# A change to a kernel

A Trainium2 kernel in raw Bass. Each change is traced through the code before it is run; then its result is given, and at the end why.

## The inputs

From the reference program:

~~~python
kernel_name = 'mk_gnn_preln_d1_gnn_r8_2f9736'
~~~

The reference program's inputs, by name, type and shape:

~~~text
x: float32 [6250, 160]
src: int32 [206250]
dst: int32 [206250]
edge_attr_10: float32 [206250, 10]
edge_attr_4: float32 [206250, 4]
node_vec1: float32 [6250, 1]
L0_gnn_W_si0: float32 [64, 64]
L0_gnn_W_si1: float32 [32, 32]
L0_gnn_W_l1_0: float32 [64, 64]
L0_gnn_W_l1_1: float32 [32, 32]
L0_gnn_W_l2_00: float32 [64, 64]
L0_gnn_W_l2_10: float32 [32, 64]
L0_gnn_W_l2_01: float32 [64, 32]
L0_gnn_W_l2_11: float32 [32, 32]
L0_gnn_W_fc1: float32 [10, 100]
L0_gnn_W_fc2: float32 [100, 192]
~~~

## The kernel

This version passes the check below. Parts that the changes do not touch are left out, as marked.

~~~python
import numpy as np
import concourse.bass as bass
from concourse import mybir
from contextlib import ExitStack
P = 128
N = 6250
E = 206250
MUL0, MUL1 = 64, 32
C = MUL0 + 3 * MUL1
N_BASIS, N_RADIAL = 10, 100
NW = 2 * MUL0 + 2 * MUL1
BLOCKS = -(-N // P)
CHUNK = 7
CHUNKS = BLOCKS // CHUNK
assert CHUNKS % 2
STORES = CHUNKS + 1
Z = MUL0 + 2 * MUL1
assert Z == P
UNITS = [(0, 2), (2, 4), (4, 6), (6, CHUNK)]
# ... lines 20 to 26 stand in the diff
assert len(AHEAD_UNITS) == NU
assert NU % 2 == 0
assert CHUNKS * CHUNK == BLOCKS
NP = BLOCKS * P
ROWS = BLOCKS + AHEAD
T = 4
W = 32
V = 5
G = 4
HALF = 2
TURNS = -(-E // (P * T * G))
GROUPS = TURNS * G
TILES = GROUPS * T
EDGE_GROUPS = -(-E // (P * T))
LEFT = EDGE_GROUPS - (TURNS - 1) * G
# ... lines 42 to 57 stand in the diff
EPS = 1e-5
K_RADIAL = float(np.sqrt(2.0) / np.sqrt(N_BASIS))
K_SUM = float(0.5 / np.sqrt(16.0) / np.sqrt(MUL0 + MUL1) / np.sqrt(N_RADIAL))
K_DOT = float(1.0 / np.sqrt(3.0))
F32 = mybir.dt.float32
I32 = mybir.dt.int32
ALU = mybir.AluOpType
ACT = mybir.ActivationFunctionType
AX = mybir.AxisListType
def gnn_layer(nc, x, x_a, src, dst, radial, attr, avec, w_lin, w_lin_z, w_self, w_self_z, w_last, wf1, wf2, out):
    ctx = ExitStack()
    with ctx:
        def sb(name, shape, dt=F32):
            return ctx.enter_context(nc.sbuf_tensor(name, shape, dt))
        def sem(name):
            return ctx.enter_context(nc.semaphore(name))
        table = nc.dram_tensor("table", (NP, C), F32).ap()
        sums_d = nc.dram_tensor("sums_d", (ND, 4 * P), F32).ap()
        acc = sb("acc", [P, 4, NA])
        xres = sb("xres", [P, BLOCKS, C])
        a_sb = sb("a_sb", [P, BLOCKS])
        dst_i = sb("dst_i", [P, TILES], I32)
        dst_rel = sb("dst_rel", [P, TILES])
        iota_i = sb("iota_i", [P, W], I32)
# ... lines 82 to 89 stand in the diff
        wself = sb("wself", [P, P])
        wselfz = sb("wselfz", [P, MUL1])
        w_fc1 = sb("w_fc1", [N_BASIS, N_RADIAL])
        w_fc2 = sb("w_fc2", [N_RADIAL, NW])
        w_out = sb("w_out", [P, 4, C])
        stats = sb("stats", [P, AHEAD_CHUNK, 6])
        mean_var = sb("mean_var", [P, AHEAD_CHUNK, 2])
        eps = sb("eps", [P, 1])
        std = sb("std", [P, AHEAD_CHUNK])
# ... lines 99 to 101 left out
        hid = sb("hid", [P, CHUNK, C])
        hid_t = sb("hid_t", [P, 2, 2, 2 * P])
        idx = sb("idx", [P, 2, HALF * T], I32)
# ... lines 105 to 111 stand in the diff
        hot = sb("hot", [P, 2, T, V, W])
# ... lines 113 to 122 stand in the diff
        same, same_before, dst_bc = (spare[:, n * P:(n + 1) * P] for n in range(3))
        lower = sb("lower", [P, P])
        dst_col = sb("dst_col", [P, 1])
        repeats = sb("repeats", [P, 1])
        trash_i = sb("trash_i", [P, 1], I32)
        trash = sb("trash", [P, 1])
        away = sb("away", [P, 1])
        idx_sum = sb("idx_sum", [P, 1], I32)
# ... lines 131 to 133 left out
        ps_h = ps("ps_h", [P, 2, 512])
        ps_w = ps("ps_w", [P, 2, T, 256])
        ps_s = ps("ps_s", [P, 2, 512])
        sp_passed, dve_passed, pool_passed = sem("sp_passed"), sem("dve_passed"), sem("pool_passed")
        ld_x = [sem(f"ld_x{p}") for p in range(2)]
        ld_dst = sem("ld_dst")
        ld_a = sem("ld_a")
        ld_w = sem("ld_w")
        ld_wnode = sem("ld_wnode")
# ... lines 143 to 148 stand in the diff
        flag_sum = sem("flag_sum")
        flag_set = sem("flag_set")
        order_step = sem("order_step")
        w_scaled = sem("w_scaled")
        w_end_scaled = sem("w_end_scaled")
# ... lines 154 to 168 left out
        gathered = [sem(f"gathered{j}") for j in range(G)]
# ... lines 170 to 176 left out
        msg_done = sem("msg_done")
        win_done = sem("win_done")
        acc_done = sem("acc_done")
        g_zeroed, g_free, g_loaded, g_rows, g_fc1, g_relu, g_fc2 = (
            sem("g_" + n) for n in ("zeroed", "free", "loaded", "rows", "fc1", "relu", "fc2"))
# ... lines 182 to 190 left out
        out_v = out.rearrange("(b p) c -> p b c", p=P)
        base_ps = ps_w[:, 0, 2:4, :].rearrange("p a c -> p (a c)")
        flag_ps = ps_w[0:1, 1, 3, 0:1]
# ... lines 194 to 211 stand in the diff
                windowed()
        block = ctx.enter_context(nc.Block())
        @block.sync
        def _(sp):
            def load_x(c):
                if c >= 2:
                    sp.wait_ge(ld_x[c % 2], 16 * (c // 2))
                    sp.sem_inc(sp_passed, 1)
                at = slice(c * CHUNK, (c + 1) * CHUNK)
                sp.dma_start(xres[:, at, :], x_v[:, at, :]).then_inc(ld_x[c % 2], 16)
            for c in range(CHUNKS):
                load_x(c)
            def load_half(i, c, first):
                k = i * 2 + c
                if not first:
                    sp.wait_ge(fc1_done, (k - 1) * HALF)
                    sp.sem_inc(sp_passed, 1)
                sp.dma_start(rad[:, c, :], radial[:, bass.ds(k * HALF * GE, HALF * GE)]).then_inc(ld_rad[c], 16)
                if not first:
                    for j in range(HALF * c, HALF * c + HALF):
# ... lines 232 to 238 stand in the diff
                    sp.sem_inc(sp_passed, 1)
                sp.dma_start(attr_sb[:, c, :, :], attr[:, bass.ds(k * HALF * T, HALF * T), :]).then_inc(ld_attr[c], 16)
            for c in range(2):
                load_half(0, c, True)
            def store_table(c, stores, parity, lo, hi):
                sp.wait_ge(l_done, c * NU + NU)
                sp.sem_inc(sp_passed, 1)
                if stores is not None:
                    sp.wait_ge(table_out, stores * 16)
                sp.dma_start(table_v[:, bass.ds(c * CHUNK + lo, hi - lo), :], l_st[:, parity, lo:hi, :]).then_inc(table_out, 16)
            store_table(0, None, 0, 0, CHUNK)
            store_table(1, 1, 1, 0, CHUNK)
# ... lines 251 to 253 left out
            for units, (lo, hi) in enumerate(UNITS):
                sp.wait_ge(l_done, (CHUNKS - 1) * NU + units + 1)
                sp.sem_inc(sp_passed, 1)
                sp.dma_start(table_v[:, (CHUNKS - 1) * CHUNK + lo:(CHUNKS - 1) * CHUNK + hi, :],
                             l_st[:, (CHUNKS - 1) % 2, lo:hi, :]).then_inc(table_end, 16)
            def store_out(c, lo, hi):
                sp.wait_ge(fin_done, c * CHUNK + hi)
                sp.sem_inc(sp_passed, 1)
                at = bass.ds(c * CHUNK + lo, hi - lo)
                sp.dma_start(out_v[:, at, :], xres[:, at, :]).then_inc(stored, 16)
            def store_rest(begin):
                with sp.Fori(begin, CHUNKS - 1) as c:
                    store_out(c, 0, CHUNK)
                store_out(CHUNKS - 1, 0, CHUNK - 1)
                store_out(CHUNKS - 1, CHUNK - 1, CHUNK)
            def store_block(b):
                sp.wait_ge(fin_done, b + 1)
                sp.sem_inc(sp_passed, 1)
                at = bass.ds(b, 1)
                sp.dma_start(out_v[:, at, :], xres[:, at, :]).then_inc(stored, 16)
            def windowed():
                for c in range(2):
                    load_half(1, c, False)
                def pair(k):
# ... lines 278 to 286 stand in the diff
                    load_half(TURNS - 1, c, False)
                for b in range(IN_LOOP - 1, BLOCKS):
                    store_block(b)
                sp.wait_ge(stored, 16 * BLOCKS)
            def general():
                for loaded in (*ld_rad, *ld_idx, *ld_attr):
                    sp.wait_ge(loaded, 16)
                sp.wait_ge(zeroed, 1)
                with sp.Fori(0, ND // P) as b:
                    sp.dma_start(sums_d[bass.ds(b * P, P), :], acc[:, 0, 0:4 * P]).then_inc(g_zeroed, 16)
                with sp.Fori(0, GROUPS) as g:
                    sp.wait_ge(g_free, g + 1)
                    sp.sem_inc(sp_passed, 1)
                    sp.dma_start(rad[:, 0, 0:GE], radial[:, bass.ds(g * GE, GE)]).then_inc(g_loaded, 16)
                    sp.dma_start(idx[:, 0, 0:T], src[:, bass.ds(g * T, T)]).then_inc(g_loaded, 16)
                    sp.dma_start(attr_sb[:, 0, 0:T, :], attr[:, bass.ds(g * T, T), :]).then_inc(g_loaded, 16)
                sp.wait_ge(g_turn, TILES + 1)
                with sp.Fori(0, BLOCKS) as b:
                    sp.wait_ge(g_block_free, b + 1)
                    sp.sem_inc(sp_passed, 1)
                    sp.dma_start(rows_in, sums_d[bass.ds(b * P, P), :]).then_inc(g_block_in, 16)
# ... lines 308 to 311 left out
        def _(pool):
            nc.gpsimd.memset(ident[:, :], 0.0).then_inc(consts, 1)
            nc.gpsimd.memset(ones[:, :], 1.0).then_inc(consts, 1)
            nc.gpsimd.memset(eps[:, :], EPS).then_inc(consts, 1)
            nc.gpsimd.iota(iota_i[:, :], pattern=[[1, W]], base=0, channel_multiplier=0).then_inc(consts, 1)
            pool.wait_ge(consts, 4)
            nc.gpsimd.affine_select(out=ident[:, :], in_=ident[:, :], compare_op=ALU.not_equal, fill=1.0, base=0,
                                    pattern=[[-1, P]], channel_multiplier=1).then_inc(consts, 1)
            nc.gpsimd.tensor_copy(iota_w[:, :], iota_i[:, :]).then_inc(consts, 1)
            nc.gpsimd.affine_select(out=lower[:, :], in_=ones[:, :], compare_op=ALU.is_gt, fill=0.0, base=0,
# ... lines 322 to 354 stand in the diff
            def gather_group(i, j, first, landed):
                if j % HALF == 0 or (isinstance(i, int) and i * G + j - 1 in AHEAD_GROUPS):
                    pool.wait_ge(ld_idx[j // HALF], i * 16 + 16)
                if not first:
                    pool.wait_ge(msg_done, (i * G + j - G + 1) * 4)
                    pool.sem_inc(pool_passed, 1)
                for t in range(T):
                    col = (j % HALF) * T + t
                    nc.gpsimd.indirect_dma_start(
                        out=y[:, j, t, :], out_offset=None, in_=table,
                        in_offset=bass.IndirectOffsetOnAxis(ap=idx[:, j // HALF, col:col + 1], axis=0),
# ... lines 366 to 378 left out
            def general():
                table_stored()
                pool.wait_ge(g_zeroed, 16 * (ND // P))
                pool.sem_inc(g_turn, 1)
                with pool.Fori(0, GROUPS) as g:
                    pool.wait_ge(g_loaded, g * 48 + 48)
                    pool.sem_inc(pool_passed, 1)
                    for t in range(T):
                        nc.gpsimd.indirect_dma_start(
                            out=y[:, 0, t, :], out_offset=None, in_=table,
                            in_offset=bass.IndirectOffsetOnAxis(ap=idx[:, 0, t:t + 1], axis=0),
                        ).then_inc(g_rows, 16)
                    for t in range(T):
                        n = g * T + t
                        pool.wait_ge(g_taken, n + 1)
                        pool.sem_inc(pool_passed, 1)
# ... lines 395 to 399 left out
                        pool.sem_inc(g_turn, 1)
            by_path(pool, windowed, general)
        @block.scalar
        def _(act):
# ... lines 404 to 406 left out
            act.dma_start(dst_i[:, :], dst).then_inc(ld_dst, 16)
            for n, g in enumerate(AHEAD_GROUPS):
                act.dma_start(ahead_idx[:, n * T:(n + 1) * T], src[:, g * T:(g + 1) * T]).then_inc(ld_ahead, 16)
# ... lines 410 to 414 left out
            act.wait_ge(consts, 3)
            def deviation(c, n, first=False):
                act.wait_ge(aggr_done, c + 1)
                if not first:
                    act.wait_ge(rstd_done, c)
                nc.scalar.activation(std[:, 0:n], mean_var[:, 0:n, 1], ACT.Sqrt, bias=eps[:, :], scale=1.0).then_inc(std_done, 1)
            def normalize(b, n):
# ... lines 422 to 430 stand in the diff
                    lo, hi = units[u]
                    act.wait_ge(tr_done, c * NU + u + 1)
                    nc.scalar.activation(hid_t[:, u % 2, 0:hi - lo, :], ps_h[:, u % 2, 0:(hi - lo) * 2 * P].rearrange("p (b k) -> p b k", k=2 * P),
                                         ACT.Copy).then_inc(hidt_done, 1)
                for u in range(NU):
                    if u < NU - 1:
                        for b in range(*units[u + 1]):
# ... lines 438 to 451 stand in the diff
            nc.scalar.activation(early[:, :], eps[:, :], ACT.Sqrt)
            deviation(0, CHUNK, True)
            act.wait_ge(norm_done, 1)
            for b in range(*UNITS[0]):
                normalize(b, b)
            with act.Fori(0, CHUNKS - 1) as c:
                chunk(c, UNITS, UNITS)
            chunk(CHUNKS - 1, UNITS, AHEAD_UNITS)
            for c in range(CHUNKS, NODE_CHUNKS):
                chunk(c, AHEAD_UNITS, AHEAD_UNITS if c < NODE_CHUNKS - 1 else None)
            def relu(g, s, first):
# ... lines 463 to 465 left out
                nc.scalar.activation(hr[:, s, :], ps_h[0:N_RADIAL, s, 0:GE], ACT.Relu, scale=K_RADIAL).then_inc(relu_done, 1)
            def move_block(b, n, bank):
                act.wait_ge(tr_done, b + (NODE_UNITS + 1))
# ... lines 469 to 478 stand in the diff
                            move_block(k - LAG, 0, 1)
# ... lines 480 to 489 stand in the diff
                for n, b in enumerate(range(IN_LOOP, BLOCKS)):
                    normalize(b, n)
                    move_block(b, n, n)
                act.wait_ge(acc_done, 4 * (TURNS - 1) * G)
                act.wait_ge(fin_mm, IN_LOOP)
                copy_block(IN_LOOP)
                act.wait_ge(acc_done, 4 * EDGE_GROUPS)
                act.wait_ge(fin_mm, IN_LOOP + 1)
                copy_block(IN_LOOP + 1)
            def general():
                with act.Fori(0, GROUPS) as g:
                    act.wait_ge(g_fc1, g + 1)
                    nc.scalar.activation(hr[:, 0, :], ps_h[0:N_RADIAL, 0, 0:GE], ACT.Relu, scale=K_RADIAL).then_inc(g_relu, 1)
                act.wait_ge(g_block_free, BLOCKS + 1)
# ... lines 504 to 513 left out
        def _(dve):
            def statistics(c, some):
                if c < CHUNKS:
                    dve.wait_ge(ld_x[c % 2], 16 * (c // 2) + 16)
                else:
                    dve.wait_ge(ahead_rows[c - CHUNKS], 16 * AHEAD_CHUNK)
# ... lines 520 to 526 stand in the diff
                if c > 0:
                    dve.wait_ge(norm_done, c)
                for b in range(chunk_size(c)):
                    ins = nc.vector.bn_aggr(mean_var[:, b, :], stats[:, b, :])
                ins.then_inc(aggr_done, 1)
            def normalizers(c):
                dve.wait_ge(std_done, c + 1)
                n = chunk_size(c)
                at = slice(first_of(c), first_of(c) + n)
                nc.vector.reciprocal(rstd[:, at], std[:, 0:n]).then_inc(rstd_done, 1)
                dve.wait_ge(rstd_done, c + 1)
                nc.vector.scalar_tensor_tensor(shift[:, at], mean_var[:, 0:n, 0], -1.0, rstd[:, at], ALU.mult, ALU.mult).then_inc(norm_done, 1)
            def take(c, u):
                if 2 <= c < CHUNKS and u == 0:
                    dve.wait_ge(table_out, c * 16 - 16)
                lo, hi = units_of(c)[u]
                dve.wait_ge(node_mm, c * NU + u + 1)
# ... lines 544 to 551 stand in the diff
            aggregate(0)
            dve.wait_ge(ld_wnode, 32)
            for part, scale in ((wl[:, 0:MUL0], MUL0 ** -0.5), (wl[:, MUL0:P], MUL1 ** -0.5), (wlz[:, :], MUL1 ** -0.5)):
                nc.vector.tensor_scalar(part, part, float(scale), None, ALU.mult).then_inc(w_scaled, 1)
            normalizers(0)
            statistics(1, range(CHUNK))
            aggregate(1)
            dve.wait_ge(ld_a, 16)
            def distances():
                dve.wait_ge(base_bc, 1)
                dve.wait_ge(dst_step, 2)
                by_group = dst_rel[:, :].rearrange("p (g t) -> p g t", t=T)
# ... lines 564 to 581 stand in the diff
            def chunk(c, between):
                for u in range(NU):
                    if u == 0 and c + 2 < NODE_CHUNKS:
                        statistics(c + 2, range(0, 4))
                    if u == 1 and c + 1 < NODE_CHUNKS:
                        normalizers(c + 1)
                    if u == 2 and c + 2 < NODE_CHUNKS:
                        statistics(c + 2, range(4, chunk_size(c + 2)))
                    if u == 3 and c + 2 < NODE_CHUNKS:
                        aggregate(c + 2)
                    take(c, u)
                    if u in between:
                        between[u]()
            chunk(0, {})
            chunk(1, {0: distances})
            chunk(2, {0: farthest})
            chunk(3, {0: nearest})
            chunk(4, {0: lowest})
            chunk(5, {})
# ... lines 601 to 607 stand in the diff
            def edge_dots(j, rows, lo=0, hi=T):
                nc.vector.tensor_tensor(dots[:, lo:hi, :, :], vectors(rows, lo, hi),
                                        attr_of(j, 1, 4, lo, hi).unsqueeze(3).to_broadcast([P, hi - lo, 3, MUL1]),
                                        ALU.mult).then_inc(dots_done, 1)
            def sum_dots(lo=0, hi=T):
                nc.vector.tensor_reduce(dot[:, lo:hi, :], dots[:, lo:hi, :, :].rearrange("p t d u -> p t u d"), AX.X, ALU.add).then_inc(dot_done, 1)
            def vectors(rows, lo, hi):
                return rows[:, lo:hi, MUL0:C].rearrange("p t (d u) -> p t d u", d=3)
            def scalar_products(rows, s, lo=0, hi=T):
                nc.vector.tensor_tensor(msg[:, s, lo:hi, 0:2 * MUL0].rearrange("p t (k u) -> p t k u", k=2),
                                        ps_w[:, s, lo:hi, 0:2 * MUL0].rearrange("p t (k u) -> p t k u", k=2),
                                        rows[:, lo:hi, 0:MUL0].unsqueeze(2).to_broadcast([P, hi - lo, 2, MUL0]), ALU.mult).then_inc(msg_done, 1)
            def vector_products(rows, s, lo=0, hi=T):
                nc.vector.tensor_tensor(msg[:, s, lo:hi, 2 * MUL0:M - MUL1].rearrange("p t (d u) -> p t d u", d=3),
                                        ps_w[:, s, lo:hi, 2 * MUL0:NW - MUL1].unsqueeze(2).to_broadcast([P, hi - lo, 3, MUL1]),
                                        vectors(rows, lo, hi), ALU.mult).then_inc(msg_done, 1)
            def dot_products(s, lo=0, hi=T):
                nc.vector.tensor_tensor(msg[:, s, lo:hi, M - MUL1:M], ps_w[:, s, lo:hi, NW - MUL1:NW], dot[:, lo:hi, :], ALU.mult).then_inc(msg_done, 1)
            def which(g, s):
                nc.vector.tensor_tensor(hot[:, s, :, 0, :], iota_w[:, :].unsqueeze(1).to_broadcast([P, T, W]),
                                        dst_rel[:, bass.ds(g * T, T)].unsqueeze(2).to_broadcast([P, T, W]),
                                        ALU.is_equal).then_inc(hot_done, 1)
            def weigh(g, j, s):
                dve.wait_ge(hot_done, g + 1)
                nc.vector.tensor_tensor(hot[:, s, :, 1:V, :], hot[:, s, :, 0:1, :].to_broadcast([P, T, 4, W]),
                                        attr_of(j, 0, 4).unsqueeze(3).to_broadcast([P, T, 4, W]), ALU.mult).then_inc(msg_done, 1)
            def messages(i, j):
                g, s = i * G + j, j % 2
                if j % HALF == 0:
# ... lines 637 to 644 stand in the diff
                    rows = y[:, j, :, :]
                    dve.wait_ge(gathered[j], landed_of(i, j) * (16 * T) + 16 * T)
                    edge_dots(j, rows)
# ... lines 648 to 651 left out
                scalar_products(rows, s)
                vector_products(rows, s)
# ... lines 654 to 672 left out
            def finish(b, frm):
                xr = xres[:, bass.ds(b, 1), :].rearrange("p b c -> p (b c)")
                nc.vector.scalar_tensor_tensor(xr, frm, a_sb[:, bass.ds(b, 1)], xr, ALU.mult, ALU.add).then_inc(fin_done, 1)
            def accumulate(g, s, base, first, block=None):
# ... lines 677 to 682 left out
                for rows, slots, cols in ((slice(0, MUL0), slice(0, 1), slice(0, W)),
                                          (slice(MUL0, P), slice(0, 3), slice(W, 4 * W)),
                                          (slice(0, 3 * MUL1), slice(3, 4), slice(5 * W, 6 * W)),
                                          (slice(3 * MUL1, P), slice(3, 4), slice(4 * W, 5 * W))):
                    to = acc[rows, slots, bass.ds(base, W)]
                    nc.vector.tensor_tensor(to, to, p[rows, cols].rearrange("p (v n) -> p v n", n=W), ALU.add).then_inc(acc_done, 1)
            def base_of(g):
                return dve.value_load(dst_i[0:1, bass.ds(g * T, 1)], min_val=0, max_val=N - 1)
            def windowed():
                def pair(k, first, last_of_block):
                    for j in range(2 * G):
                        g = k * (2 * G) + j
                        messages(k * 2 + j // G, j % G)
# ... lines 696 to 704 stand in the diff
                    if j < LEFT - 1:
                        messages(TURNS - 1, j)
                    else:
                        last_messages()
                    accumulate(g - 1, (g - 1) % 2, base_of(g - 1), False)
                dve.wait_ge(fin_mm, IN_LOOP + 1)
                finish(IN_LOOP, last_products(IN_LOOP))
                accumulate(EDGE_GROUPS - 1, (EDGE_GROUPS - 1) % 2, base_of(EDGE_GROUPS - 1), False)
                dve.wait_ge(fin_mm, BLOCKS)
                finish(IN_LOOP + 1, last_products(IN_LOOP + 1))
            def general():
                nc.vector.memset(full, 0.0)
                dve.sem_inc(g_free, 1)
                with dve.Fori(0, GROUPS) as g:
# ... lines 719 to 728 left out
                    for t in range(T):
# ... lines 730 to 732 left out
                        nc.vector.tensor_copy(dst_bc, dst_col[:, :].to_broadcast([P, P])).then_inc(g_col, 1)
# ... lines 734 to 744 left out
                        dve.sem_inc(g_full, 1)
# ... lines 746 to 757 left out
                        dve.sem_inc(g_taken, 1)
                    dve.sem_inc(g_free, 1)
                dve.sem_inc(g_block_free, 1)
                with dve.Fori(0, BLOCKS) as b:
                    dve.wait_ge(g_block_turned, b + 1)
                    nc.vector.tensor_copy(acc[:, :, bass.ds(b * P, P)], ps_w[:, 0, :, 0:P]).then_inc(g_block_free, 1)
                with dve.Fori(0, BLOCKS) as b:
                    dve.wait_ge(fin_mm, b + 1)
                    finish(b, ps_w[:, 0, 0, 0:C])
# ... lines 767 to 773 stand in the diff
                if not first:
                    pe.wait_ge(hidt_done, c * NU + u - 1)
                for n, b in enumerate(range(lo, hi)):
                    nc.tensor.transpose(ps_h[:, u % 2, n * 2 * P:n * 2 * P + P], hid[:, b, 0:P], ident[:, :])
                    ins = nc.tensor.transpose(ps_h[:, u % 2, n * 2 * P + P:(n + 1) * 2 * P], hid[:, b, C - P:C], ident[:, :])
                ins.then_inc(tr_done, 1)
            def turn_ahead(c, u):
                lo, hi = AHEAD_UNITS[u]
# ... lines 782 to 790 stand in the diff
                    lo, hi = units[u]
                    pe.wait_ge(hidt_done, c * NU + u + 1)
                    if u >= 2 or not first:
                        pe.wait_ge(l_done, c * NU + u - 1)
                    for n in range(hi - lo):
                        nc.tensor.matmul(ps_w[:, u % 2, n, 0:P], hid_t[:, u % 2, n, 0:P], wl[:, :], start=True, stop=True)
                        ins = nc.tensor.matmul(ps_w[:, u % 2, n, P:C], hid_t[:, u % 2, n, P:2 * P], wlz[:, :], start=True, stop=True)
                    ins.then_inc(node_mm, 1)
                for u in range(NU):
                    if u < NU - 1 and units is UNITS:
                        turn(c, u + 1, first and u == 0)
                    elif u < NU - 1:
                        turn_ahead(c, u + 1)
                    elif following is UNITS:
                        turn(c + 1, 0)
                    elif following is AHEAD_UNITS:
                        turn_ahead(c + 1, 0)
                    if first and u == 0:
                        pe.wait_ge(w_scaled, 3)
# ... lines 810 to 820 stand in the diff
            with pe.Fori(1, CHUNKS - 1) as c:
                chunk(c, UNITS, UNITS)
            chunk(CHUNKS - 1, UNITS, AHEAD_UNITS, last=True)
            for c in range(CHUNKS, NODE_CHUNKS):
                chunk(c, AHEAD_UNITS, AHEAD_UNITS if c < NODE_CHUNKS - 1 else None)
            pe.wait_ge(w_end_scaled, 6)
            def fc1(i, j):
                if j % HALF == 0:
                    pe.wait_ge(ld_rad[j // HALF], i * 16 + 16)
                nc.tensor.matmul(ps_h[0:N_RADIAL, j % 2, 0:GE], w_fc1[:, :], rad[:, j // HALF, (j % HALF) * GE:(j % HALF + 1) * GE],
                                 start=True, stop=True).then_inc(fc1_done, 1)
            def fc2(g, s):
                pe.wait_ge(relu_done, g + 1)
                for t in range(T):
                    ins = nc.tensor.matmul(ps_w[:, s, t, 0:NW], hr[:, s, t * P:(t + 1) * P], w_fc2[:, :], start=True, stop=True)
                ins.then_inc(fc2_done, 1)
            def turn_block(b, n, bank):
                pe.wait_ge(hid_done, b + (ROWS + 1))
                nc.tensor.transpose(ps_h[:, bank, 0:P], hid[:, n, 0:P], ident[:, :])
                nc.tensor.transpose(ps_h[:, bank, P:2 * P], hid[:, n, C - P:C], ident[:, :]).then_inc(tr_done, 1)
            def last_linear(b, n, o):
# ... lines 842 to 844 left out
                for d in (1, 2):
                    at = slice(MUL0 + MUL1 * d, MUL0 + MUL1 * (d + 1))
                    nc.tensor.matmul(o[:, at], fin_in[:, d, :], w_out[:, d, at], start=False, stop=False)
                nc.tensor.matmul(o[:, 0:Z], hid_t[:, n, 0, 0:P], wself[:, :], start=False, stop=False)
                nc.tensor.matmul(o[:, Z:C], hid_t[:, n, 0, P:2 * P], wselfz[:, :], start=False, stop=True).then_inc(fin_mm, 1)
# ... lines 850 to 854 left out
            def sum_products(b):
                o = last_products(b)
                pe.wait_ge(fin_copied, b + 1)
                for d in (1, 2):
                    at = slice(MUL0 + MUL1 * d, MUL0 + MUL1 * (d + 1))
                    nc.tensor.matmul(o[:, at], fin_in[:, d, :], w_out[:, d, at], start=False, stop=False, skip_group_check=True)
                nc.tensor.matmul(o[:, 0:MUL0 + MUL1], fin_in[:, 0, :], w_out[:, 0, 0:MUL0 + MUL1], start=False, stop=False, skip_group_check=True)
                nc.tensor.matmul(o[:, 0:C], fin_in[:, 3, :], w_out[:, 3, :], start=False, stop=True, skip_group_check=True).then_inc(fin_mm, 1)
            def windows(g, s, first, block=None):
                pe.wait_ge(msg_done, g * 4 + 4)
# ... lines 865 to 870 left out
                for t in range(T):
                    ins = nc.tensor.matmul(ps_s[:, s, 4 * W:8 * W], msg[:, s, t, P:M], hot[:, s, t, 0:4, :], start=(t == 0), stop=(t == T - 1))
                ins.then_inc(win_done, 1)
            def last_windows():
                g, s = EDGE_GROUPS - 1, (EDGE_GROUPS - 1) % 2
                pe.wait_ge(acc_done, (g - 1) * 4)
                for h in range(2):
                    pe.wait_ge(msg_done, g * 4 + 4 + 3 * h)
                    for t in range(h * (T // 2), (h + 1) * (T // 2)):
                        nc.tensor.matmul(ps_s[:, s, 0:4 * W], msg[:, s, t, 0:P], hot[:, s, t, 1:V, :],
                                         start=(t == 0), stop=(t == T - 1), skip_group_check=True)
                        ins = nc.tensor.matmul(ps_s[:, s, 4 * W:8 * W], msg[:, s, t, P:M], hot[:, s, t, 0:4, :],
                                               start=False, stop=(t == T - 1), skip_group_check=True)
                ins.then_inc(win_done, 1)
            def node_stage_left():
                pe.wait_ge(l_done, NODE_UNITS)
            def windowed():
                def pair(k, first, finish):
                    for j in range(2 * G):
                        g = k * (2 * G) + j
                        if finish and j == 3:
                            pe.wait_ge(hidt_done, k - LAG + (NODE_UNITS + 1))
                        fc1(k * 2 + j // G, j % G)
                        if first and j == 1:
                            node_stage_left()
                        if j >= 1 or not first:
                            fc2(g - 1, (j - 1) % 2)
                        if finish and j == 2:
                            turn_block(k - LAG, 0, 1)
                        if j >= 2 or not first:
                            windows(g - 2, j % 2, first and j < 4, k - LAG if finish and j == 7 else None)
# ... lines 902 to 921 left out
            def general():
                node_stage_left()
                with pe.Fori(0, GROUPS) as g:
                    pe.wait_ge(g_loaded, g * 48 + 48)
                    nc.tensor.matmul(ps_h[0:N_RADIAL, 0, 0:GE], w_fc1[:, :], rad[:, 0, 0:GE], start=True, stop=True).then_inc(g_fc1, 1)
                    pe.wait_ge(g_relu, g + 1)
                    for t in range(T):
                        ins = nc.tensor.matmul(ps_w[:, 0, t, 0:NW], hr[:, 0, t * P:(t + 1) * P], w_fc2[:, :], start=True, stop=True)
                    ins.then_inc(g_fc2, 1)
                    for t in range(T):
                        n = g * T + t
                        pe.wait_ge(g_col, n + 1)
                        nc.tensor.transpose(ps_s[:, 0, 0:P], dst_bc, ident[:, :]).then_inc(g_turned, 1)
                        pe.wait_ge(g_full, n + 1)
                        nc.tensor.matmul(ps_s[:, 1, :], same, full, start=True, stop=True).then_inc(g_summed, 1)
                with pe.Fori(0, BLOCKS) as b:
                    pe.wait_ge(g_block_in, b * 16 + 16)
                    for v in range(4):
                        ins = nc.tensor.transpose(ps_w[:, 0, v, 0:P], rows_in[:, v * P:(v + 1) * P], ident[:, :])
                    ins.then_inc(g_block_turned, 1)
# ... lines 942 to 949 left out
def kernel(**inputs):
# ... lines 951 to 975 left out
    for whole, w0, w1 in ((w_lin, "W_l1_0", "W_l1_1"), (w_self, "W_si0", "W_si1")):
        whole[:MUL0, :MUL0] = w[w0]
        for d in range(2):
            at = slice(MUL0 + MUL1 * d, MUL0 + MUL1 * (d + 1))
# ... lines 980 to 982 left out
    for d in range(3):
        at = slice(MUL0 + MUL1 * d, MUL0 + MUL1 * (d + 1))
# ... lines 985 to 996 left out
    rows = np.asarray(r.results[0]["out"])[:N]
# ... lines 998 to 1000 left out
~~~

## The check

Each version is built for the chip and then run in the instruction-level simulator with its race detector on. The run must end, and the outputs must be finite and agree with the reference within bounds. A version can fail by a data race, a semaphore race, a deadlock, NaN or inf, wrong values, a read of memory that it has not written, or a refusal by the build. The simulator fills memory that was never written with NaN and refuses most reads of bytes that still belong to an earlier tile.

## Change 1, to the kernel above

~~~diff
--- before.py
+++ after.py
@@ -20,7 +20,7 @@
 NU = len(UNITS)
 AHEAD_UNITS = [(0, 2), (2, 4), (4, 6), (6, 8)]
 AHEAD_CHUNK = 8
-AHEAD_CHUNKS = 2
+AHEAD_CHUNKS = 3
 AHEAD = AHEAD_CHUNKS * AHEAD_CHUNK
 NODE_CHUNKS = CHUNKS + AHEAD_CHUNKS
 NODE_UNITS = NODE_CHUNKS * NU
@@ -42,16 +42,22 @@
 PAIRS = TURNS // 2
 assert TURNS == 2 * PAIRS + 1
 LAG = 3
-AHEAD_GROUPS = (7, 12, 17, 22)
-AHEAD_TURNS = 6
-assert AHEAD == len(AHEAD_GROUPS) * T and sorted(g % G for g in AHEAD_GROUPS) == list(range(G))
-assert all(g < AHEAD_TURNS * G for g in AHEAD_GROUPS) and AHEAD_TURNS == 2 * LAG
+AHEAD_GROUPS = (7, 12, 17, 22, 27, 32)
+AHEAD_TURNS = 9
+EARLY = 6
+assert AHEAD == len(AHEAD_GROUPS) * T and max(AHEAD_GROUPS) < AHEAD_TURNS * G and max(AHEAD_GROUPS) < (EARLY - 1) * 2 * G
+SKIPPED = [sum(g % G == j for g in AHEAD_GROUPS) for j in range(G)]
 IN_LOOP = PAIRS - LAG
 assert IN_LOOP == BLOCKS - 2 and 2 <= LEFT
 FIN = 8 * W
 EP = TILES * P
 GE = T * P
 NA = N + W
+AHEAD_NODES = AHEAD_CHUNK * (C + 1)
+LATER = NA - AHEAD_NODES
+PIECES = 29
+NEAR = LATER - PIECES * P
+assert NEAR >= 4 * P and AHEAD_CHUNKS <= 4
 M = 2 * P
 TRASH = NP
 ND = NP + P
@@ -82,8 +88,11 @@
         iota_w = sb("iota_w", [P, W])
         ident = sb("ident", [P, P])
         ones = sb("ones", [P, P])
-        span = sb("span", [P, 6])
-        bounds = sb("bounds", [P, 3])
+        span = sb("span", [P, 8])
+        bounds = sb("bounds", [P, 4])
+        base_f = sb("base_f", [1, GROUPS])
+        least = sb("least", [1, GROUPS], I32)
+        above = sb("above", [1, GROUPS], I32)
         flag_i = sb("flag_i", [1, 1], I32)
         wl = sb("wl", [P, P])
         wlz = sb("wlz", [P, MUL1])
@@ -105,7 +114,6 @@
         attr_sb = sb("attr_sb", [P, 2, HALF * T, 4])
         rad = sb("rad", [N_BASIS, 2, HALF * GE])
         y = sb("y", [P, G, T, C])
-        ahead = sb("ahead", [P, AHEAD, C + 1])
         ahead_idx = sb("ahead_idx", [P, AHEAD], I32)
         hr = sb("hr", [N_RADIAL, 2, GE])
         msg = sb("msg", [P, 2, T, M])
@@ -113,10 +121,7 @@
         dots = sb("dots", [P, T, 3, MUL1])
         dot = sb("dot", [P, T, MUL1])
         fin_in = sb("fin_in", [P, 4, P])
-        base_f = fin_in[0:1, :, :].rearrange("p v n -> p (v n)")[:, 0:GROUPS]
         l_st = y[:, :, :, :].rearrange("p g t c -> p (g t c)")[:, 0:2 * CHUNK * C].rearrange("p (n b c) -> p n b c", n=2, b=CHUNK)
-        least = acc[:, 0, 0:TILES].bitcast(I32)
-        above = msg[:, :, :, :].rearrange("p s t m -> p (s t m)")[:, 0:TILES].bitcast(I32)
         spare = msg[:, 1, :, :].rearrange("p t m -> p (t m)")
         full, sums = spare[:, 0:4 * P], spare[:, 4 * P:8 * P]
         spare = hot[:, 1, :, :, :].rearrange("p t v w -> p (t v w)")
@@ -143,6 +148,7 @@
         ld_ahead = sem("ld_ahead")
         ahead_rows = [sem(f"ahead_rows{h}") for h in range(AHEAD_CHUNKS)]
         zeroed = sem("zeroed")
+        cleared = sem("cleared")
         consts = sem("consts")
         dst_step = sem("dst_step")
         base_bc = sem("base_bc")
@@ -194,18 +200,18 @@
         def last_products(b):
             return ps_h[:, b - IN_LOOP, 2 * P:2 * P + C]
         def landed_of(i, j):
-            return sum(n * G + j not in AHEAD_GROUPS for n in range(i)) if isinstance(i, int) else i - 1
+            return sum(n * G + j not in AHEAD_GROUPS for n in range(i)) if isinstance(i, int) else i - SKIPPED[j]
         def units_of(c):
             return UNITS if c < CHUNKS else AHEAD_UNITS
         def chunk_size(c):
             return CHUNK if c < CHUNKS else AHEAD_CHUNK
         def first_of(c):
             return c * CHUNK if c < CHUNKS else BLOCKS + (c - CHUNKS) * AHEAD_CHUNK
-        def ahead_part(c, lo, hi):
-            return slice((c - CHUNKS) * AHEAD_CHUNK + lo, (c - CHUNKS) * AHEAD_CHUNK + hi)
+        def ahead_of(c):
+            return acc[:, c - CHUNKS, LATER:NA].rearrange("p (n c) -> p n c", c=C + 1)
         def by_path(eng, windowed, general):
             eng.wait_ge(flag_set, 1)
-            outside = eng.value_load(flag_i[0:1, 0:1], min_val=0, max_val=3 * P)
+            outside = eng.value_load(flag_i[0:1, 0:1], min_val=0, max_val=4 * P)
             with eng.If(outside):
                 general()
             with eng.Else():
@@ -232,7 +238,7 @@
                         landed = landed_of(i, j)
                         if not isinstance(landed, int) or landed > 0:
                             sp.wait_ge(gathered[j], landed * (16 * T))
-                    sp.sem_inc(sp_passed, 1)
+                            sp.sem_inc(sp_passed, 1)
                 sp.dma_start(idx[:, c, :], src[:, bass.ds(k * HALF * T, HALF * T)]).then_inc(ld_idx[c], 16)
                 if not first:
                     sp.wait_ge(msg_done, (k - 1) * HALF * 4)
@@ -278,9 +284,11 @@
                     for i in (k * 2, k * 2 + 1):
                         for c in range(2):
                             load_half(i, c, False)
-                for k in range(1, LAG + 1):
+                for k in range(1, EARLY):
                     pair(k)
-                with sp.Fori(LAG + 1, PAIRS) as k:
+                    if k > LAG:
+                        store_block(k - (LAG + 1))
+                with sp.Fori(EARLY, PAIRS) as k:
                     pair(k)
                     store_block(k - (LAG + 1))
                 for c in range(2):
@@ -322,33 +330,34 @@
                                     pattern=[[-1, P]], channel_multiplier=1).then_inc(consts, 1)
             nc.gpsimd.iota(trash_i[:, :], pattern=[[1, 1]], base=TRASH, channel_multiplier=1).then_inc(consts, 1)
             nc.gpsimd.memset(bounds[:, 0:1], float(W) - 0.5).then_inc(consts, 1)
-            nc.gpsimd.memset(bounds[:, 1:3], -0.5).then_inc(consts, 1)
-            pool.wait_ge(consts, 10)
+            nc.gpsimd.memset(bounds[:, 1:2], float(NEAR - W) + 0.5).then_inc(consts, 1)
+            nc.gpsimd.memset(bounds[:, 2:4], -0.5).then_inc(consts, 1)
+            nc.gpsimd.memset(span[:, :], 0.0).then_inc(consts, 1)
+            pool.wait_ge(consts, 12)
             nc.gpsimd.tensor_copy(trash[:, :], trash_i[:, :]).then_inc(consts, 1)
-            ramp = PAIRS * 2 * G * T
-            nc.gpsimd.iota(least[:, 0:ramp], pattern=[[P, PAIRS], [0, ramp // PAIRS]], base=-P * (LAG - 1),
+            ramp = PAIRS * 2 * G
+            nc.gpsimd.iota(least[:, 0:ramp], pattern=[[P, PAIRS], [0, 2 * G]], base=-P * (LAG - 1),
                            channel_multiplier=0).then_inc(order_step, 1)
-            nc.gpsimd.iota(least[:, ramp:TILES], pattern=[[0, TILES - ramp]], base=P * (IN_LOOP + 1),
+            nc.gpsimd.iota(least[:, ramp:GROUPS], pattern=[[0, GROUPS - ramp]], base=P * (IN_LOOP + 1),
                            channel_multiplier=0).then_inc(order_step, 1)
             pool.wait_ge(order_step, 2)
             pool.wait_ge(ld_dst, 16)
-            nc.gpsimd.tensor_copy(base_f, dst_i[0:1, 0:TILES:T]).then_inc(dst_step, 1)
+            nc.gpsimd.tensor_copy(base_f[:, :], dst_i[0:1, 0:TILES:T]).then_inc(dst_step, 1)
             nc.gpsimd.tensor_copy(dst_rel[:, :], dst_i[:, :]).then_inc(dst_step, 1)
-            nc.gpsimd.tensor_tensor(above, dst_i[:, :], least, ALU.subtract).then_inc(order_step, 1)
+            nc.gpsimd.tensor_tensor(above[:, :], dst_i[0:1, 0:TILES:T], least[:, :], ALU.subtract).then_inc(order_step, 1)
+            pool.wait_ge(ld_ahead, 16 * len(AHEAD_GROUPS))
+            for n in range(AHEAD):
+                nc.gpsimd.indirect_dma_start(
+                    out=ahead_of(CHUNKS + n // AHEAD_CHUNK)[:, n % AHEAD_CHUNK, :], out_offset=None, in_=x_a,
+                    in_offset=bass.IndirectOffsetOnAxis(ap=ahead_idx[:, n:n + 1], axis=0),
+                ).then_inc(ahead_rows[n // AHEAD_CHUNK], 16)
             pool.wait_ge(ld_w, 80)
             for n, (part, scale) in enumerate(((wself[:, 0:MUL0], MUL0 ** -0.5), (wself[:, MUL0:P], MUL1 ** -0.5),
                                                (wselfz[:, :], MUL1 ** -0.5), (w_out[:, 0:3, :], K_SUM),
                                                (w_out[0:3 * MUL1, 3, :], K_SUM), (w_out[3 * MUL1:P, 3, :], K_SUM * K_DOT))):
                 nc.gpsimd.tensor_scalar(part, part, float(scale), None, ALU.mult).then_inc(w_end_scaled, 1)
                 pool.wait_ge(w_end_scaled, n + 1)
-            pool.wait_ge(ld_ahead, 16 * len(AHEAD_GROUPS))
-            for n in range(AHEAD):
-                nc.gpsimd.indirect_dma_start(
-                    out=ahead[:, n, :], out_offset=None, in_=x_a,
-                    in_offset=bass.IndirectOffsetOnAxis(ap=ahead_idx[:, n:n + 1], axis=0),
-                ).then_inc(ahead_rows[n // AHEAD_CHUNK], 16)
-            pool.wait_ge(order_step, 3)
-            nc.gpsimd.memset(acc[:, :, :], 0.0).then_inc(zeroed, 1)
+            nc.gpsimd.memset(acc[:, :, 0:NEAR], 0.0).then_inc(zeroed, 1)
             def table_stored():
                 pool.wait_ge(table_out, 16 * (CHUNKS - 1))
                 pool.wait_ge(table_end, 16 * NU)
@@ -422,9 +431,10 @@
                 at = bass.ds(b, 1)
                 nc.scalar.activation(hid[:, n, :], xres[:, at, :].rearrange("p b c -> p (b c)"), ACT.Relu,
                                      bias=shift[:, at], scale=rstd[:, at]).then_inc(hid_done, 1)
-            def normalize_ahead(n):
-                at = BLOCKS + n
-                nc.scalar.activation(ahead[:, n, 0:C], ahead[:, n, 0:C], ACT.Relu,
+            def normalize_ahead(c, b):
+                at = first_of(c) + b
+                row = ahead_of(c)[:, b, 0:C]
+                nc.scalar.activation(row, row, ACT.Relu,
                                      bias=shift[:, at:at + 1], scale=rstd[:, at:at + 1]).then_inc(hid_done, 1)
             def chunk(c, units, following):
                 def move(u):
@@ -438,14 +448,14 @@
                             if units is UNITS:
                                 normalize(c * CHUNK + b, b)
                             else:
-                                normalize_ahead((c - CHUNKS) * AHEAD_CHUNK + b)
+                                normalize_ahead(c, b)
                     elif following:
                         act.wait_ge(norm_done, c + 2)
                         for b in range(*following[0]):
                             if following is UNITS:
                                 normalize((c + 1) * CHUNK + b, b)
                             else:
-                                normalize_ahead((c + 1 - CHUNKS) * AHEAD_CHUNK + b)
+                                normalize_ahead(c + 1, b)
                     move(u)
                     if u == 0 and following:
                         deviation(c + 1, following[-1][1])
@@ -469,10 +479,25 @@
                 nc.scalar.activation(hid_t[:, n, 0, :], ps_h[:, bank, 0:2 * P], ACT.Copy).then_inc(hidt_done, 1)
             def copy_block(b):
                 nc.scalar.activation(fin_in[:, :, :], acc[:, :, bass.ds(b * P, P)], ACT.Copy).then_inc(fin_copied, 1)
+            def clear(lo, hi):
+                nc.scalar.activation(acc[:, :, lo:hi], ones[:, 0:1].unsqueeze(2).to_broadcast([P, 4, hi - lo]), ACT.Copy,
+                                     scale=0.0).then_inc(cleared, 1)
+            def clear_behind(k, j):
+                spread = 3 * 2 * G
+                if 1 <= k <= 3:
+                    n = (k - 1) * 2 * G + j
+                    for piece in range(n * PIECES // spread, (n + 1) * PIECES // spread):
+                        clear(NEAR + piece * P, NEAR + (piece + 1) * P)
+                if k == EARLY - 1:
+                    if j == 0:
+                        act.wait_ge(msg_done, (max(AHEAD_GROUPS) + 1) * 4)
+                    clear(LATER + j * (C + 1), LATER + (j + 1) * (C + 1))
             def windowed():
                 def pair(k, first, finish):
                     for j in range(2 * G):
                         relu(k * (2 * G) + j, j % 2, first and j < 2)
+                        if isinstance(k, int):
+                            clear_behind(k, j)
                         if finish and j == 1:
                             normalize(k - LAG, 0)
                         if finish and j == 2:
@@ -480,10 +505,9 @@
                         if finish and j == 3:
                             act.wait_ge(acc_done, k * (8 * G))
                             copy_block(k - LAG)
-                pair(0, True, False)
-                with act.Fori(1, LAG) as k:
-                    pair(k, False, False)
-                with act.Fori(LAG, PAIRS) as k:
+                for k in range(EARLY):
+                    pair(k, k == 0, k >= LAG)
+                with act.Fori(EARLY, PAIRS) as k:
                     pair(k, False, True)
                 for j in range(LEFT):
                     relu((TURNS - 1) * G + j, j % 2, False)
@@ -520,7 +544,7 @@
                 if c > 0:
                     dve.wait_ge(aggr_done, c)
                 for b in some:
-                    rows = xres[:, c * CHUNK + b, :] if c < CHUNKS else ahead[:, (c - CHUNKS) * AHEAD_CHUNK + b, 0:C]
+                    rows = xres[:, c * CHUNK + b, :] if c < CHUNKS else ahead_of(c)[:, b, 0:C]
                     nc.vector.bn_stats(stats[:, b, :], rows).then_inc(bn_done, 1)
             def aggregate(c):
                 dve.wait_ge(bn_done, first_of(c) + chunk_size(c))
@@ -544,8 +568,7 @@
                 if c < CHUNKS:
                     to, a = l_st[:, c % 2, lo:hi, :], a_sb[:, c * CHUNK + lo:c * CHUNK + hi].unsqueeze(2)
                 else:
-                    at = ahead_part(c, lo, hi)
-                    to, a = ahead[:, at, 0:C], ahead[:, at, C:C + 1]
+                    to, a = ahead_of(c)[:, lo:hi, 0:C], ahead_of(c)[:, lo:hi, C:C + 1]
                 nc.vector.tensor_tensor(to, ps_w[:, u % 2, 0:hi - lo, 0:C], a.to_broadcast([P, hi - lo, C]),
                                         ALU.mult).then_inc(l_done, 1)
             statistics(0, range(CHUNK))
@@ -564,18 +587,20 @@
                 nc.vector.tensor_tensor(by_group, by_group, base_ps[:, 0:GROUPS].unsqueeze(2).to_broadcast([P, GROUPS, T]),
                                         ALU.subtract).then_inc(dst_step, 1)
             def farthest():
+                dve.wait_ge(consts, 13)
                 dve.wait_ge(dst_step, 3)
                 nc.vector.tensor_reduce(span[:, 0:1], dst_rel[:, :], AX.X, ALU.max).then_inc(dst_step, 1)
             def nearest():
-                nc.vector.tensor_reduce(span[:, 1:2], dst_rel[:, :], AX.X, ALU.min).then_inc(dst_step, 1)
+                nc.vector.tensor_reduce(span[:, 2:3], dst_rel[:, :], AX.X, ALU.min).then_inc(dst_step, 1)
             def lowest():
                 dve.wait_ge(order_step, 3)
-                nc.vector.tensor_reduce(span[:, 2:3], above, AX.X, ALU.min).then_inc(dst_step, 1)
+                nc.vector.tensor_reduce(span[0:1, 3:4], above[:, :], AX.X, ALU.min).then_inc(dst_step, 1)
+                nc.vector.tensor_reduce(span[0:1, 1:2], base_f[:, 0:EARLY * 2 * G], AX.X, ALU.max).then_inc(dst_step, 1)
             def outside():
-                dve.wait_ge(consts, 11)
-                dve.wait_ge(dst_step, 6)
-                nc.vector.tensor_tensor(span[:, 3:4], span[:, 0:1], bounds[:, 0:1], ALU.is_gt).then_inc(dst_step, 1)
-                nc.vector.tensor_tensor(span[:, 4:6], span[:, 1:3], bounds[:, 1:3], ALU.is_lt).then_inc(dst_step, 1)
+                dve.wait_ge(consts, 13)
+                dve.wait_ge(dst_step, 7)
+                nc.vector.tensor_tensor(span[:, 4:6], span[:, 0:2], bounds[:, 0:2], ALU.is_gt).then_inc(dst_step, 1)
+                nc.vector.tensor_tensor(span[:, 6:8], span[:, 2:4], bounds[:, 2:4], ALU.is_lt).then_inc(dst_step, 1)
             def take_flag():
                 dve.wait_ge(flag_sum, 1)
                 nc.vector.tensor_copy(flag_i[:, :], flag_ps).then_inc(flag_set, 1)
@@ -601,7 +626,8 @@
             chunk(6, {0: outside, 2: take_flag})
             chunk(7, {})
             chunk(8, {})
-            dve.wait_ge(consts, 11)
+            chunk(9, {})
+            dve.wait_ge(consts, 13)
             dve.wait_ge(zeroed, 1)
             def attr_of(j, a, b, lo=0, hi=T):
                 return attr_sb[:, j // HALF, (j % HALF) * T + lo:(j % HALF) * T + hi, a:b]
@@ -637,8 +663,8 @@
                     dve.wait_ge(ld_attr[j // HALF], i * 16 + 16)
                 which(g, s)
                 if isinstance(i, int) and g in AHEAD_GROUPS:
-                    n = AHEAD_GROUPS.index(g)
-                    rows = ahead[:, n * T:(n + 1) * T, :]
+                    n = AHEAD_GROUPS.index(g) * T
+                    rows = ahead_of(CHUNKS + n // AHEAD_CHUNK)[:, n % AHEAD_CHUNK:n % AHEAD_CHUNK + T, :]
                     dve.wait_ge(l_done, NODE_UNITS)
                     edge_dots(j, rows)
                 else:
@@ -696,9 +722,10 @@
                         if j >= 1 or not first:
                             accumulate(g - 1, (j - 1) % 2, base_of(g - 1), first and j == 1,
                                        k - LAG if last_of_block and j == 6 else None)
-                for k in range(LAG):
-                    pair(k, k == 0, False)
-                with dve.Fori(LAG, PAIRS) as k:
+                for k in range(EARLY):
+                    pair(k, k == 0, k >= LAG)
+                dve.wait_ge(cleared, PIECES + AHEAD_CHUNK)
+                with dve.Fori(EARLY, PAIRS) as k:
                     pair(k, False, True)
                 for j in range(LEFT):
                     g = (TURNS - 1) * G + j
@@ -767,7 +794,7 @@
             by_path(dve, windowed, general)
         @block.tensor
         def _(pe):
-            pe.wait_ge(consts, 11)
+            pe.wait_ge(consts, 13)
             def turn(c, u, first=False):
                 lo, hi = UNITS[u]
                 pe.wait_ge(hid_done, c * CHUNK + hi)
@@ -782,9 +809,9 @@
                 pe.wait_ge(hid_done, first_of(c) + hi)
                 pe.wait_ge(hidt_done, c * NU + u - 1)
                 for n in range(hi - lo):
-                    b = (c - CHUNKS) * AHEAD_CHUNK + lo + n
-                    nc.tensor.transpose(ps_h[:, u % 2, n * 2 * P:n * 2 * P + P], ahead[:, b, 0:P], ident[:, :])
-                    ins = nc.tensor.transpose(ps_h[:, u % 2, n * 2 * P + P:(n + 1) * 2 * P], ahead[:, b, C - P:C], ident[:, :])
+                    row = ahead_of(c)[:, lo + n, :]
+                    nc.tensor.transpose(ps_h[:, u % 2, n * 2 * P:n * 2 * P + P], row[:, 0:P], ident[:, :])
+                    ins = nc.tensor.transpose(ps_h[:, u % 2, n * 2 * P + P:(n + 1) * 2 * P], row[:, C - P:C], ident[:, :])
                 ins.then_inc(tr_done, 1)
             def chunk(c, units, following, first=False, last=False):
                 def linear(u):
@@ -810,11 +837,11 @@
                     linear(u)
                     if first and u == 0:
                         pe.wait_ge(dst_step, 1)
-                        nc.tensor.matmul(base_ps[:, 0:GROUPS], ones[0:1, :], base_f, start=True, stop=True).then_inc(base_bc, 1)
+                        nc.tensor.matmul(base_ps[:, 0:GROUPS], ones[0:1, :], base_f[:, :], start=True, stop=True).then_inc(base_bc, 1)
                     if last and u == 1:
-                        pe.wait_ge(dst_step, 8)
-                        for n in range(3):
-                            ins = nc.tensor.matmul(flag_ps, ones[:, 0:1], span[:, 3 + n:4 + n], start=(n == 0), stop=(n == 2))
+                        pe.wait_ge(dst_step, 9)
+                        for n in range(4):
+                            ins = nc.tensor.matmul(flag_ps, ones[:, 0:1], span[:, 4 + n:5 + n], start=(n == 0), stop=(n == 3))
                         ins.then_inc(flag_sum, 1)
             turn(0, 0, True)
             chunk(0, UNITS, UNITS, first=True)
~~~

### Trace

1. Hunks in order.
 - Constants: AHEAD_CHUNKS 2→3, six ahead groups, AHEAD_TURNS 9, EARLY 6, SKIPPED, and LATER, PIECES, NEAR.
 - `span` 8 wide, `bounds` 4 wide; `base_f`, `least`, `above` become own `[1, GROUPS]` tensors; `ahead` removed.
 - New semaphore `cleared`.
 - `landed_of`, `ahead_of` (a view of `acc`), `max_val` 4P.
 - Sync: `sp_passed` indent; store loop peeled to EARLY.
 - Pool: bounds, span memset, consts counts, order checks on `[1, 404]`, ahead DMAs moved up, memset only `0:NEAR`.
 - Scalar: `normalize_ahead`, `clear`, `clear_behind`, peeled pairs.
 - Vector: ahead rows from `acc`, new span columns, chunk 9, wait on `cleared`.
 - Tensor: consts 13, ahead rows, four flag matmuls, dst_step 9.

2. Constants. BLOCKS 49, CHUNKS 7, C 160, TURNS 101, PAIRS 50, GROUPS 404, TILES 1616, EDGE_GROUPS 403, LEFT 3, IN_LOOP 47. AHEAD is 24 = 6*4. The largest ahead group is 32, below 36 and below 40. NA = 6282, AHEAD_NODES = 8*161 = 1288, LATER = 4994, 29*128 = 3712, NEAR = 1282 ≥ 512. SKIPPED is [2, 1, 1, 2]. The asserts hold. NODE_CHUNKS 10, NODE_UNITS 40, ROWS 73.

3. Space. `ahead` gave back 16*161*4 = 10304 bytes per partition. The three rows cost 3*1616 = 4848 and the other growth is about a hundred bytes. The total shrinks.

4. Consts count. ident, ones, eps, iota 4; select 5, iota_w 6, lower 7, trash_i 8, then bounds 9, 10, 11 and span 12, matching `pool.wait_ge(consts, 12)`; trash is 13. Vector and Tensor wait for 13. Could `farthest` write `span` before the Pool memset? `dve.wait_ge(consts, 13)` stands before it.

5. dst_step count. Pool gives 1 (`base_f`) and 2 (`dst_rel`); distances 3, farthest 4, nearest 5, lowest 6 and 7. `outside` waits 7, which also covers the same-engine read after write that the Trainium skill on VectorE says needs a semaphore. Two compares give 9; Tensor waits 9. `base_f` is read by Vector after `distances` waited 2, and by Tensor after 1. `above` is read after `order_step` 3.

6. Flag contents. Column 1 is written on partition 0 only, and column 3 likewise. Are the other partitions NaN? The span memset gives 0, which is neither > 1250.5 nor < -0.5. Columns 4:6 compare 0:2 with 31.5 and 1250.5; 6:8 compare 2:4 with -0.5. The four matmuls read columns 4 to 7. The iota patterns fill 50*8 = 400 and 4 = 404 entries. The order test now looks at bases only; as `dst_rel` ≥ 0 is tested too, every destination lies at or above its base. With about 33 edges a node, group 47 has a base near 730, below 1250, if edges come sorted as the windows need.

7. Ahead rows in `acc`. `ahead_of(c)` is slot 0, 1 or 2, columns 4994:6282, split as 8 by 161. Does anything else write there early? The Pool memset covers 0:1282 only. `least` no longer aliases slot 0, so dropping `order_step` 3 before the memset leaves no conflict. The DMAs write 24 rows; each `ahead_rows[h]` gets 8*16, and `statistics` waits 128. `ahead_idx` is covered by `ld_ahead` 96, six loads from the scalar queue.

8. Node chunks. Chunk 9: `first_of` 65, bn_done 73, hid_done 73; `turn_block` waits ROWS+1 = 74 for block 0. `take` overwrites the ahead rows in place after `node_mm`, which follows the transposes and the Scalar copy. Vector runs chunks 0 to 9, giving l_done 40 = NODE_UNITS.

9. Messages. Group 27 has index 4: n = 16, chunk 9, rows 0:4. Group 32: n = 20, rows 4:8. Group 12: n = 4, chunk 7, rows 4:8. All of these pairs have integer k below EARLY, so the ahead branch is reachable for each. `l_done` 40 is waited on first.

10. Gather counts. In the register loop i starts at 12 and both skips of j = 0 (turns 3, 8) and j = 3 (turns 1, 6) are past, so i - SKIPPED[j] equals the integer sum. With group 32 skipped, group 33 waits on `ld_idx[0]` by the `j-1` clause, so no half is gathered without its index wait. The Pool loop that calls this (366 to 378) is left out.

11. `sp_passed`. The increment goes from once per half to once per emitted wait. From i = 1 on every landed count is at least 1 (`landed_of(2, 3)` = 1), so two occur. No printed wait uses `sp_passed`.

12. Stores. k = 4 stores block 0, k = 5 block 1, the loop 6..49 stores 2..45, then 46, 47, 48. That is 49, as `16 * BLOCKS` asks. Block 0 is finished in Vector pair 3 and needs no later load.

13. Clearing the middle. For k = 1..3, n runs 0..23; n = 0 takes piece 0, n = 23 takes pieces 27 and 28. All 29 pieces are covered, to column 4994. The source `ones[:, 0:1]` broadcasts to `[P, 4, 128]`; `act.wait_ge(consts, 3)` covers the ones memset. ScalarE computes func(scale*in+bias) by the Trainium skill on ScalarE, so 0*1 gives 0.

14. Does an accumulate meet an uncleared or half-cleared column? The test bounds the bases of groups 0..47 to 1250, so windows end by 1282 = NEAR. In pair 5 Vector reaches accumulate(46); `dve.wait_ge(cleared, PIECES + AHEAD_CHUNK)` stands before accumulate(47). Early `copy_block` reads blocks 0..2, below 384, covered by `zeroed` through `acc_done`.

15. Clearing the ahead columns. At k = 5, j = 0 the wait is msg_done 33*4 = 132, all four increments of group 32, the last reader. `edge_dots` feeds the dot products counted there. j = 0..7 clears 8*161 = 1288 columns in all four slots. `cleared` ends at 29 + 8 = 37. Pool's DMAs and Tensor's transposes reach Scalar through `ahead_rows`, `tr_done` and the Vector chain.

16. Deadlock? Scalar waits 132 after relu(40); fc1(40) comes behind windows(37), which waited for msg_done 152, so the wait is already met. Vector waits for clear j = 7, issued after relu(47). relu(47) needs fc1(47), behind windows(44) only. Scalar's copy at k = 5 wants acc_done 160, group 39, which Vector accumulates at g = 40. No cycle.

17. Does the interleaved footprint of `acc[:, :, lo:hi]` conflict with concurrent accumulates? The columns are disjoint in every slot. `copy_block` likewise reads all four slots strided while Vector writes other columns, so disjointness by address is what matters.

18. Unrolled k gives integer block 0 to `accumulate`; lines 677 to 682 that test it are left out. `move_block` and `normalize` take integers through `bass.ds` and plain sums.

19. General path. It reads `acc[:, 0, 0:512]`, inside NEAR, then overwrites columns 0..6271 of every slot by block copies. Later readers use only those.

20. Weighing. No fault was found. The riskiest new access is the Scalar clear over the live ahead rows, closed by `act.wait_ge(msg_done, (max(AHEAD_GROUPS) + 1) * 4)`, and on the other side by Vector's wait on `cleared`. What remains is left-out lines and the integer block 0. The forecast is a pass.

Verdict before the run: it passes the check (chance of passing: 88 in 100).

### Result

The version failed with a data race.

~~~text
RaceCondition: Serialization hazard (Pool instruction with Q7 core 6 reading SBUF partitions 96-111 then Pool instruction with Q7 core 0 reading SBUF partitions 96-111): the earlier instruction completes at semaphore $110 >= 128 and engine Pool has only waited for $110 >= 0 when the current instruction issues; two Q7 cores both reading, or both writing, the same 16 SBUF partitions at the same time can corrupt data and hang the Pool engine (seen on trn2 hardware). Make the Pool engine wait for the earlier instruction's completion before it issues the current one.
Earlier instruction:
I-726 :  PL DMACopy out=[dt.float32@acc_set+6121:[[25128, 128], [1, 161]]] in=[dt.float32@in_x_a_set:[[161, 6272], [1, 161]], dt.int32@ahead_idx_set+7:[[24, 128], [1, 1]], R[Pool_last_index_724]] queue=qPoolDynamic mode=Copy oob_is_err=True cce_op=AluOpType.bypass single_packet=False ant_dge_precooked=False  update:S[ahead_rows0]+=16
Current instruction:
I-786 :  PL TensorScalarPtr wait:S[w_end_scaled]>=5 out=[dt.float32@w_out_set+61920:[[640, 32], [1, 160]]] in=[dt.float32@w_out_set+61920:[[640, 32], [1, 160]], 0.0007365695637359871] op0=AluOpType.mult reverse0=False op1=AluOpType.bypass reverse1=False apply_transpose=False is_tensor_scalar_addr=False is_scalar_tensor_tensor=False is_tensor_tensor_scan=False negate_second_output=False  update:S[w_end_scaled]++1
~~~

## Trying a fix

The message pairs two reads of partitions 96-111. I-726 is ahead gather n = 7: `ahead_idx` column 7, output 4994 + 7*161 = 6121, counted by `ahead_rows0`, complete at 128. I-786 is the sixth scaling, `w_out[3*MUL1:P, 3, :]`, at 96*640 + 480 = 61920. Its cores count from partition 96, so core 0 reads what core 6 reads for the gather. The change moved the gathers before the scalings; `w_end_scaled` orders no gather, leaving `ahead_rows0` waited to 0. While the gathers stay ahead of the sixth scaling on Pool, the repair must supply completion of all 24 gathers, since all three semaphores cover the same partitions. Waiting before the sixth scaling keeps the gathers early; the other printed Pool compute operands start at partition 0.

~~~diff
--- before.py
+++ after.py
@@ -356,4 +356,7 @@
                                                (wselfz[:, :], MUL1 ** -0.5), (w_out[:, 0:3, :], K_SUM),
                                                (w_out[0:3 * MUL1, 3, :], K_SUM), (w_out[3 * MUL1:P, 3, :], K_SUM * K_DOT))):
+                if n == 5:
+                    for arrived in ahead_rows:
+                        pool.wait_ge(arrived, 16 * AHEAD_CHUNK)
                 nc.gpsimd.tensor_scalar(part, part, float(scale), None, ALU.mult).then_inc(w_end_scaled, 1)
                 pool.wait_ge(w_end_scaled, n + 1)
~~~

Each ahead semaphore receives 8*16 = 128, so three full-count waits finish every gather before core 0 turns to partition 96. The gathers need only `ld_ahead` and nothing later from Pool, so the waits close no cycle; `w_end_scaled` still reaches 6 and no space is added. The last scaling and the `acc` memset merely issue later. The remaining risk is a fault the first one hid, in the peeled loops, the clears or left-out lines. Chance of passing: 80 in 100.

The patched version passed the check.

The patched version passed, so the three waits of 128 remove the reported overlap in the check; it was not run on a chip. They cure the fault: every gather must be complete before the scaling that starts at partition 96. The gathers stay early and still may overlap the first five scalings. Given up is their overlap with the sixth scaling and with all later Pool work. The code shows no other printed place to mend.

## Why change 1 failed

The deciding rule is the message's own: two Q7 cores may not both read, or both write, the same 16 partitions at once. The Trainium skill's GPSIMD page adds that consecutive Pool instructions are no barrier between cores. Before the change, `pool.wait_ge(w_end_scaled, n + 1)` completed all six scalings before the first gather issued. The hazard is real on trn2, so a chip could have corrupted data or a hung Pool engine; no chip was run.

The trace in hindsight. Step 1 recorded "ahead DMAs moved up", but no later step compared the gathers' partitions with those of the scalings that now follow them on Pool. Step 7 followed their destinations in `acc`, Vector's wait of 128 on `ahead_rows[h]` and the load of `ahead_idx` before them. It did not ask which Q7 cores read `ahead_idx`, or when those reads end. Step 20 then said "No fault was found" and ranked Scalar's clear as the riskiest access, which is not where the run failed.

Printed code was enough: the last slice starts at 3 * 32 = 96, the gathers' offsets start at 0, and between them Pool waits only on `ld_w` and `w_end_scaled`, neither raised by a gather.

Recounted, the figures of steps 13 to 16 hold: 29 pieces, `cleared` 37, `msg_done` 132 and 152, `acc_done` 160. The patched version's pass showed no second fault behind the first.

To carry over. When Pool gathers are moved ahead of Pool compute, list each neighbour's start partition, the offset reads included, and where the starts differ, look for a Pool wait or an explicit drain that covers the earlier instruction's completion.
